# Cross-attention, expert-gated attention, second cross-attention, and a top-8 expert feed-forward layer

A Trainium2 kernel in raw Bass, and a series of changes to it. Each change is traced through the code, then its result is given.

`setup` loads weights, builds constants and starts 16 zero fills of `k.table_in`; a loop of two passes then prepares keys and values for the second cross-attention in `context_c`. A loop over the four batches follows: `attention_a` loads `k.x` and scatters the normalised rows that the previous pass left in `k.xr` to the slots in `k.slot`, and `route` normalises the new `k.x` into `k.xr` and picks slots for it. `experts` scatters the last batch and runs 32 experts through a ring of six SBUF slots: sync loads, tensor transposes and multiplies, scalar copies and applies Silu, vector multiplies and reads out, scalar stores to `k.table_out`. `combine` gathers eight rows per token and adds them with their weights. Semaphores order the engines, and `k.scattered`, made outside `k.sem`, counts fills and scatters over the whole kernel.

## The inputs

The reference program's inputs, by name, type and shape:

~~~text
x: float32 [4, 512, 256]
ctx_1024: float32 [4, 1601, 256]
mask_Bx1xSxS2_ik1: int32 [4, 1, 512, 1601]
L0_xattn_Wq: float32 [256, 256]
L0_xattn_bq: float32 [256]
L0_xattn_Wk: float32 [256, 256]
L0_xattn_bk: float32 [256]
L0_xattn_Wv: float32 [256, 256]
L0_xattn_bv: float32 [256]
L0_ffn_w_q: float32 [256, 512]
L0_ffn_w_k: float32 [256, 512]
L0_ffn_w_gate: float32 [256, 64]
L0_ffn_value_experts: float32 [8, 8, 256, 64]
L0_ffn_output_experts: float32 [8, 8, 64, 256]
L1_xattn_wq_w: float32 [256, 256]
L1_xattn_wq_b: float32 [256]
L1_xattn_wk_w: float32 [256, 256]
L1_xattn_wk_b: float32 [256]
L1_xattn_wv_w: float32 [256, 256]
L1_xattn_wv_b: float32 [256]
L1_xattn_fo_w: float32 [256, 256]
L1_xattn_fo_b: float32 [256]
L1_ffn_gate_weight: float32 [32, 256]
L1_ffn_gate_up_proj: float32 [32, 384, 256]
L1_ffn_down_proj: float32 [32, 256, 192]
~~~

## The kernel

This version passes the check below. Parts that the changes do not touch are left out, as marked.

~~~python
from contextlib import ExitStack, contextmanager
import numpy as np
import concourse.bass as bass
from concourse import mybir
ALU = mybir.AluOpType
ACT = mybir.ActivationFunctionType
AX_X = mybir.AxisListType.X
F32 = mybir.dt.float32
BF16 = mybir.dt.bfloat16
I32 = mybir.dt.int32
P = 128
NB, S, D = 4, 512, 256
SK = 1601
NT = S // P
NC = D // P
NKT = -(-SK // P)
KW = [min(P, SK - P * i) for i in range(NKT)]
BANK = 512
NKC = -(-SK // BANK)
KC = [min(BANK, SK - BANK * i) for i in range(NKC)]
EPS = 1e-5
SCALE_A = float(D) ** -0.5
HB, DB, EB = 8, 64, 8
SCALE_B = float(DB) ** -0.5
NJ = EB // 2
HC, DC = 16, 16
SCALE_C = float(D) ** -0.5
NG, GH = 4, 4
NS = 3
VW = 32
TERMS = [(0, 0), (0, 1), (0, 2), (1, 0), (1, 1), (2, 0)]
KROWS = len(TERMS) * DC
MASKED = -1e20
ED, KD = 32, 8
CAP, FD = 256, 192
NSLOT = ED * CAP
NE = 6
ZFILL = NSLOT // S
TWO_ONES = float(np.array(0x3F803F80, np.uint32).view(np.float32))
class Build:
    def __init__(self, nc, ctx):
        self.nc, self.ctx = nc, ctx
        self.sems = []
    def sb(self, ctx, name, shape, dt=F32):
        return ctx.enter_context(self.nc.sbuf_tensor(name, shape, dt))
    def sem(self, name):
        s = self.ctx.enter_context(self.nc.semaphore(name))
        self.sems.append(s)
        return s
# ... lines 50 to 67 left out
def norm_vector(v, k, n, x, xn):
    for t in range(NT):
        v.bn_stats(k.stats[:, t, :], x[:, t, :]).then_inc(n.stats, 1)
    for t in range(NT):
        v.wait_ge(n.stats, t + 1)
        v.bn_aggr(k.mv[:, t, :], k.stats[:, t, :]).then_inc(n.aggr, 1)
    v.wait_ge(n.std, 1)
    v.reciprocal(k.rstd[:, :], k.std[:, :]).then_inc(n.rstd, 1)
    v.wait_ge(n.rstd, 1)
    for t in range(NT):
        v.tensor_scalar(xn[:, t, :], x[:, t, :], k.mv[:, t, 0:1], k.rstd[:, t:t + 1],
                        ALU.subtract, ALU.mult).then_inc(n.normed, 1)
def norm_scalar(act, k, n):
    act.wait_ge(n.aggr, NT)
    k.nc.scalar.activation(k.std[:, :], k.mv[:, :, 1], ACT.Sqrt, bias=k.eps[:, 0:1]).then_inc(n.std, 1)
def norm_tensor(pe, k, n, xn):
    for t in range(NT):
        pe.wait_ge(n.normed, t + 1)
        for c in range(NC):
            mm = pe.transpose(k.ps[:, c, t * P:(t + 1) * P], xn[:, t, c * P:(c + 1) * P], k.ident[:, :])
    mm.then_inc(n.turned, 1)
def turned_scalar(act, k, n, xT):
    act.wait_ge(n.turned, 1)
    k.nc.scalar.copy(xT[:, 0, :], k.ps[:, 0, :]).then_inc(n.xT_a, 1)
def turned_vector(v, k, n, xT):
    v.wait_ge(n.turned, 1)
    v.tensor_copy(xT[:, 1, :], k.ps[:, 1, :]).then_inc(n.xT_v, 1)
# ... lines 95 to 97 left out
def setup(k, A):
# ... lines 99 to 101 left out
    with nc.Block(no_gpsimd_drain=True) as block:
        @block.gpsimd
        def _(g):
            g.wait_ge(zeros_done, 2)
            for i in range(ZFILL):
                g.dma_start(k.table_in.rearrange("(i p t) d -> i p t d", i=ZFILL, p=P)[i], k.xr[:, :, :]).then_inc(k.scattered, 16)
            g.memset(k.ident[:, :], 0.0).then_inc(ones_done, 1)
            g.memset(k.identb[:, :], 0.0).then_inc(ones_done, 1)
            g.memset(k.causal[:, :], 0.0).then_inc(ones_done, 1)
            g.memset(k.sel[:, :, :], 0.0).then_inc(ones_done, 1)
            g.memset(k.onesb[:, :], 1.0).then_inc(ones_done, 1)
            g.memset(k.before[:, :], 0.0).then_inc(ones_done, 1)
            g.wait_ge(ones_done, 6)
            g.affine_select(out=k.before[:, :], in_=k.before[:, :], compare_op=ALU.is_ge, fill=1.0, base=0,
                            pattern=[[-1, P]], channel_multiplier=1).then_inc(sel_done, 1)
            for m in (k.ident, k.identb):
                g.affine_select(out=m[:, :], in_=m[:, :], compare_op=ALU.not_equal, fill=1.0, base=0,
                                pattern=[[-1, P]], channel_multiplier=1).then_inc(sel_done, 1)
            g.affine_select(out=k.causal[:, :], in_=k.causal[:, :], compare_op=ALU.is_ge, fill=MASKED, base=0,
                            pattern=[[-1, P]], channel_multiplier=1).then_inc(sel_done, 1)
            for part in range(3):
                g.wait_ge(sel_done, 4 + part)
                v = k.sel[:, :, :].rearrange("p j (a i) -> p j a i", a=2)
                g.affine_select(out=v, in_=v, compare_op=ALU.not_equal, fill=1.0, base=-EB * part,
                                pattern=[[-2, NJ], [-1, 2], [0, DB]], channel_multiplier=1).then_inc(sel_done, 1)
            g.wait_ge(sel_done, 7)
        @block.vector
        def _(v):
            v.memset(k.xr[:, :, :], 0.0).then_inc(zeros_done, 1)
            v.memset(k.slot[:, :], NSLOT).then_inc(zeros_done, 1)
            v.memset(k.eps[:, :], EPS).then_inc(eps_done, 1)
            for e in range(EB):
                v.memset(k.desc[:, e:e + 1], float(EB - e)).then_inc(eps_done, 1)
            v.memset(k.gp[:, :, :], 0.0).then_inc(eps_done, 1)
            for i in range(KD):
                v.memset(k.number[:, i:i + 1], float(i + 1)).then_inc(eps_done, 1)
            for e in range(ED):
                v.memset(k.base[:, e:e + 1], float(CAP * e - NSLOT)).then_inc(eps_done, 1)
            v.memset(k.carry[:, :], 0.0).then_inc(eps_done, 1)
        @block.sync
        def _(sp):
            n = 0
            for dst, src in k.weights(A):
                sp.dma_start(dst, src).then_inc(loaded, 16)
                n += 1
            sp.wait_ge(loaded, 16 * n)
def scatter_rows(g, k):
    for t in range(NT):
        for i in range(KD):
            j = t * KD + i
            g.indirect_dma_start(out=k.table_in[:, :], out_offset=bass.IndirectOffsetOnAxis(
                ap=k.slot[:, j:j + 1], axis=0), in_=k.xr[:, t, :], in_offset=None,
                bounds_check=NSLOT - 1, oob_is_err=False).then_inc(k.scattered, 16)
def attention_a(k, A, b):
    k.ld_vx, k.ld_ox = k.sem("ld_vx"), k.sem("ld_ox")
    nc, ps = k.nc, k.ps
    n = NormSems(k, "na")
    (ld_x, ld_ctxT, ld_ctx, q_mm, q_ev, qk_mm, qk_ev, kb_mm, kb_ev, s_mm, top, top2, bias, exped, turned,
     pt_v, pt_a, pv_mm, o_ev, f_mm, f_ev, rsum, xb_done) = (
        k.sem("a_" + x) for x in (
            "ld_x", "ld_ctxT", "ld_ctx", "q_mm", "q_ev", "qk_mm", "qk_ev", "kb_mm", "kb_ev", "s_mm", "top", "top2",
            "bias", "exp", "turned", "pt_v", "pt_a", "pv_mm", "o_ev", "f_mm", "f_ev", "rsum", "xb"))
    with ExitStack() as own:
        ctxN = k.sb(own, "ctxN", [P, NKT, D])
# ... lines 166 to 177 left out
        def _(sp):
            sp.dma_start(k.x[:, :, :], A["x"][bass.ds(b, 1)].rearrange("a (t p) d -> p (a t) d", p=P)).then_inc(ld_x, 16)
            sp.dma_start(ctxT[:, :, :], A["ctxT"][bass.ds(b, 1)].rearrange("a (c p) s -> p (a c) s", p=P)).then_inc(ld_ctxT, 16)
            sp.dma_start(ctxN[:, 0:NKT - 1, :], A["ctx"][bass.ds(b, 1), 0:P * (NKT - 1)].rearrange(
                "a (t p) d -> p (a t) d", p=P)).then_inc(ld_ctx, 16)
            sp.dma_start(ctxN[0:KW[-1], NKT - 1, :], A["ctx"][bass.ds(b, 1), P * (NKT - 1):SK].rearrange(
                "a p d -> p (a d)")).then_inc(ld_ctx, 16)
            for c in range(NC):
                sp.dma_start(k.vxB[:, c], A["B_vx"][c * P:(c + 1) * P].rearrange("p h n -> p h n")).then_inc(k.ld_vx, 16)
            for a in range(2):
                for h in range(0, HB, 4):
                    sp.dma_start(k.oxB[a * DB:(a + 1) * DB, h:h + 4], A["B_ox"][h:h + 4, :, a].rearrange(
                        "h j p n -> p h j n")).then_inc(k.ld_ox, 16)
        @block.gpsimd
        def _(g):
            g.wait_ge(ld_x, 16)
            g.tensor_tensor(xb[:, :, :], k.x[:, :, :], k.bvA[:, :].unsqueeze(1).to_broadcast([P, NT, D]),
                            ALU.add).then_inc(xb_done, 1)
            scatter_rows(g, k)
        @block.tensor
        def _(pe):
            norm_tensor(pe, k, n, k.xn)
            turned_wait(pe, n)
            for m in range(NC):
                for c in range(NC):
                    mm = pe.matmul(ps[:, 2 + m, :], k.wqA[:, c, m * P:(m + 1) * P], k.xT[:, c, :],
                                   start=c == 0, stop=c == NC - 1)
                mm.then_inc(q_mm, 1)
# ... lines 206 to 227 left out
            def turn(t):
                pe.wait_ge(exped, t + 1)
                for g in range(NKC):
                    if (t, g) == (0, 0):
                        pe.wait_ge(qk_ev, NC)
                    if g % 2 == 0 and 2 * t + g // 2 > 0:
                        pe.wait_ge(pt_v, 2 * t + g // 2)
                    if g % 2 == 1 and 2 * t + g // 2 > 0:
                        pe.wait_ge(pt_a, 2 * t + g // 2)
                    for i in range(4 * g, min(4 * g + 4, NKT)):
                        mm = pe.transpose(ps[0:KW[i], 4 + g % 2, (i - 4 * g) * P:(i - 4 * g + 1) * P],
                                          prob[:, t % 2, i * P:i * P + KW[i]], k.ident[:, :])
                    mm.then_inc(turned, 1)
            def context(t):
# ... lines 242 to 269 left out
        def _(act):
            norm_scalar(act, k, n)
            turned_scalar(act, k, n, k.xT)
            for m in range(NC):
                act.wait_ge(q_mm, m + 1)
                nc.scalar.activation(qT[:, m, :], ps[:, 2 + m, :], ACT.Identity,
                                     bias=k.bqA[:, m:m + 1]).then_inc(q_ev, 1)
            for i in range(NT + 1):
                if i < NT:
                    act.wait_ge(bias, i + 1)
                    if i >= 2:
                        act.wait_ge(turned, NKC * (i - 1))
                    nc.scalar.activation(prob[:, i % 2, :], ps[:, 0:4, :].rearrange("p a n -> p (a n)")[:, 0:SK],
                                         ACT.Exp, bias=mx[:, 2, i:i + 1], scale=SCALE_A,
                                         accum_out=rs[:, 0, i:i + 1]).then_inc(exped, 1)
                if i >= 1:
                    t = i - 1
                    for g in (1, 3):
                        act.wait_ge(turned, NKC * t + g + 1)
                        w = min(4, NKT - 4 * g)
                        rows = P if w == 4 else KW[-1]
                        nc.scalar.copy(pT[0:rows, 4 * g:4 * g + w, :],
                                       ps[0:rows, 4 + g % 2, 0:w * P].rearrange("p (a n) -> p a n", n=P)).then_inc(pt_a, 1)
                    act.wait_ge(pv_mm, t + 1)
                    nc.scalar.copy(oT[:, :, :].rearrange("p c n -> p (c n)"), ps[:, 6, 0:D]).then_inc(o_ev, 1)
        @block.vector
        def _(v):
# ... lines 297 to 313 left out
            for i in range(NT + 2):
                if i < NT:
# ... lines 316 to 321 left out
                    v.tensor_scalar(mx[:, 2, i:i + 1], mx[:, 1, i:i + 1], kb[:, i:i + 1], -SCALE_A, ALU.subtract,
                                    ALU.mult).then_inc(bias, 1)
                if i >= 2:
                    finish(i - 2)
# ... lines 326 to 331 left out
def attention_b(k, A, b):
# ... lines 333 to 340 left out
    SC = [(1, 384), (2, 0), (1, 0), (0, 0)]
    ORDER = [3, 1, 0, 2]
    DONE = [1, 2, 4, 4]
    OFF = [0, 512, 896, 1152]
    POFF = [0, P, 3 * P, 6 * P]
# ... lines 346 to 365 left out
        def _(g):
            g.memset(qz[:, :, :], 0.0).then_inc(zero_q, 1)
            for u in range(HB * NT):
                h, t = u // NT, u % NT
                g.wait_ge(val_sum, u + 1)
                g.tensor_copy(val[:, t, h, 1, :], val[:, t, h, 0, :]).then_inc(val_two, 1)
# ... lines 372 to 411 left out
            def turn(h):
                pe.wait_ge(exped, NT * (h + 1))
                for g, blocks in enumerate(([(t, 0) for t in range(4)], [(t, 1) for t in range(1, 4)],
                                            [(2, 2), (3, 2), (3, 3)])):
                    if g < 2 and h >= 1:
                        pe.wait_ge(ev_v, 6 * (h - 1) + 5 + g)
                    if g == 2:
                        pe.wait_ge(ev_a, 2 * h + 1)
                    for a, (t, i) in enumerate(blocks):
                        mm = pe.transpose(ps[:, 3 + g % 2, a * P:(a + 1) * P],
                                          prob[:, h % 2, POFF[t] + i * P:POFF[t] + (i + 1) * P], k.ident[:, :])
                    mm.then_inc(turned, 1)
# ... lines 424 to 592 left out
def context_c(k, A, b):
# ... lines 594 to 597 left out
    with ExitStack() as own:
# ... lines 599 to 605 left out
        def _(sp):
            for r in range(2):
                sp.dma_start(ctxT[:, r], A["ctxT"][bass.ds(2 * b + r, 1)].rearrange("a (c p) s -> p (a c) s", p=P)).then_inc(ld_ctxT[r], 16)
            for r in range(2):
                for m in range(NC):
                    sp.wait_ge(split_k, 4 * (NC * r + m + 1))
                    sp.dma_start(k.k_parts[bass.ds(2 * b + r, 1), :, m * P:(m + 1) * P, :].rearrange("a i p s -> p (a i) s"),
                                 k3[:, r, :, m, :]).then_inc(stored, 16)
                sp.wait_ge(v_ev, NKT * (r + 1))
                sp.dma_start(k.v_all[bass.ds(2 * b + r, 1), :, 0:NKT - 1].rearrange("a p t d -> p (a t) d"),
                             vf[:, r, 0:NKT - 1]).then_inc(stored, 16)
                sp.dma_start(k.v_all[bass.ds(2 * b + r, 1), 0:KW[-1], NKT - 1].rearrange("a p d -> p (a d)"),
                             vf[0:KW[-1], r, NKT - 1]).then_inc(stored, 16)
            sp.wait_ge(stored, 16 * 2 * (NC + 2))
        @block.tensor
        def _(pe):
            for r in range(2):
                pe.wait_ge(ld_ctxT[r], 16)
                for m in range(NC):
                    for i in range(NKC):
                        if r + m:
                            pe.wait_ge(k_ev, NKC * (NC * r + m - 1) + i + 1)
                        for c in range(NC):
                            mm = pe.matmul(ps[:, i, 0:KC[i]], k.wkC[:, c, m * P:(m + 1) * P],
                                           ctxT[:, r, c, i * BANK:i * BANK + KC[i]], start=c == 0, stop=c == NC - 1)
                        mm.then_inc(k_mm, 1)
                for i in range(NKT):
                    n = NKT * r + i
                    if n >= 4:
                        pe.wait_ge(v_ev, n - 3)
                    for c in range(NC):
                        mm = pe.matmul(ps[0:KW[i], 4 + n % 4, 0:D], ctxT[:, r, c, i * P:i * P + KW[i]], k.wvC[:, c, :],
                                       start=c == 0, stop=c == NC - 1)
                    mm.then_inc(v_mm, 1)
        @block.scalar
        def _(act):
            for r in range(2):
                for m in range(NC):
                    if r:
                        act.wait_ge(split_k, 4 * (m + 1) - 2)
                    for i in range(NKC):
                        act.wait_ge(k_mm, NKC * (NC * r + m) + i + 1)
                        nc.scalar.activation(kf[:, m, i * BANK:i * BANK + KC[i]], ps[:, i, 0:KC[i]], ACT.Identity,
                                             bias=k.bkC[:, m:m + 1]).then_inc(k_ev, 1)
        @block.vector
        def _(v):
            at = 0
            for r in range(2):
                for m in range(NC):
                    v.wait_ge(k_ev, NKC * (NC * r + m + 1))
                    if at >= 8:
                        v.wait_ge(split_k, at - 4)
                    at = split3(v, split_k, at, kf[:, m, :], [k3[:, r, i, m, :] for i in range(3)], rest[:, m % 2, :])
                for i in range(NKT):
                    n = NKT * r + i
                    v.wait_ge(v_mm, n + 1)
                    v.tensor_tensor(vf[0:KW[i], r, i, :], ps[0:KW[i], 4 + n % 4, 0:D], k.bvC[0:KW[i], :], ALU.add).then_inc(v_ev, 1)
def attention_c(k, A, b):
# ... lines 664 to 666 left out
    ld_maskT = [k.sem(f"c_ld_maskT{i}") for i in range(2)]
    (ld_v, v_ev, q_mm, q_ev, split_q, stored, biasN, biasT, tail) = (
        k.sem("c_" + x) for x in ("ld_v", "v_ev", "q_mm", "q_ev", "split_q", "stored", "biasN", "biasT", "tail"))
    ld_k = [k.sem(f"d_ld_k{i}") for i in range(NS)]
    ld_q = [k.sem(f"d_ld_q{i}") for i in range(NS)]
# ... lines 672 to 676 left out
    NU = NT * GH * NKC
    with ExitStack() as own:
# ... lines 679 to 705 left out
        def _(sp):
            def load_k(g):
                for r, (i, j) in enumerate(TERMS):
                    sp.dma_start(kS[r * DC:(r + 1) * DC, g % NS, :, 0:SK], k.k_parts[bass.ds(b, 1), i, g * GH * DC:(g + 1) * GH * DC].rearrange(
                        "a (h d) s -> d (a h) s", d=DC)).then_inc(ld_k[g % NS], 16)
            def load_maskN(t):
                sp.dma_start(rawN[:, t % 2, :], A["mask"][bass.ds(b, 1), t * P:(t + 1) * P].rearrange(
                    "a p s -> p (a s)")).then_inc(ld_maskN[t % 2], 16)
            load_maskN(0)
            load_k(0)
            sp.wait_ge(stored, 16)
            load_maskN(1)
            sp.dma_start(vf[:, 0:NKT - 1, :], k.v_all[bass.ds(b, 1), :, 0:NKT - 1, :].rearrange("a p t d -> p (a t) d")).then_inc(ld_v, 16)
            sp.dma_start(vf[0:KW[-1], NKT - 1, :], k.v_all[bass.ds(b, 1), 0:KW[-1], NKT - 1, :].rearrange("a p d -> p (a d)")).then_inc(ld_v, 16)
            for t in range(2, NT):
                sp.wait_ge(biasN, t - 1)
                load_maskN(t)
            for j, (i, w) in enumerate(pairs):
                if j >= 2:
                    sp.wait_ge(biasT, j - 1)
                rows = KW[i + w - 1]
                sp.dma_start(rawT[0:rows, j % 2, 0:w, :], A["maskT"][bass.ds(b, 1), i * P:i * P + (w - 1) * P + rows].rearrange(
                    "a (w p) s -> p (a w) s", w=w)).then_inc(ld_maskT[j % 2], 16)
            for g in range(1, NS):
                load_k(g)
                load_q(sp, g)
            for g in range(NG):
                sp.wait_ge(m_row, g + 1)
                for i in range(3):
                    sp.dma_start(qS[KROWS + i:KROWS + i + 1, g % NS, :, :],
                                 mrow[i * GH:(i + 1) * GH, :]).then_inc(ld_m, 16)
                if g >= 1 and g + NS - 1 < NG:
                    sp.wait_ge(s_mm, 2 * NKT * g)
                    load_k(g + NS - 1)
                    load_q(sp, g + NS - 1)
            sp.wait_ge(f_ev, NT)
            sp.dma_start(k.x_mid[bass.ds(b, 1)].rearrange("a (t p) d -> p (a t) d", p=P), k.x[:, :, :]).then_inc(saved, 16)
            sp.wait_ge(saved, 16)
        @block.gpsimd
        def _(g):
            for i in range(NS):
                g.memset(kS[KROWS:KROWS + 3, i, :, :].rearrange("p h s -> p (h s)").bitcast(F32), TWO_ONES).then_inc(ones, 1)
            g.wait_ge(ones, NS)
            g.tensor_tensor(xb[:, :, :], k.x[:, :, :], k.boC[:, :].unsqueeze(1).to_broadcast([P, NT, D]),
                            ALU.add).then_inc(xb_done, 1)
            g.memset(vaug[:, :, :, DC:DC + 1], 1.0).then_inc(tail, 1)
            g.memset(vaug[:, :, :, DC + 1:VW], 0.0).then_inc(tail, 1)
            for j, (i, w) in enumerate(pairs):
                g.wait_ge(ld_maskT[j % 2], 16 * (j // 2 + 1))
                g.tensor_scalar(maskT[0:KW[i], i:i + w, :], rawT[0:KW[i], j % 2, 0:w, :], 0.0, MASKED, ALU.is_equal,
                                ALU.mult).then_inc(biasT, 1)
        @block.tensor
        def _(pe):
# ... lines 759 to 793 left out
            def values(g, i, between):
                w = KW[i]
                pe.wait_ge(exped, 2 * (NKT * g + i) + 2)
                if g == 0 and i == 0:
                    pe.wait_ge(tail, 2)
                    pe.wait_ge(v_ev, 2)
                if g >= 1 and i == 0:
                    pe.wait_ge(acc_ev, g)
                for h in range(GH):
                    mm = pe.matmul(ps[VW * h:VW * (h + 1), 4, :], vaug[0:w, i, GH * g + h, :],
                                   prob[0:w, i % 2, h, :], start=i == 0, stop=i == NKT - 1)
                    if h % 2:
                        between()
                mm.then_inc(pv_mm, 1)
            def turn_out(g):
                pe.wait_ge(acc_ev, g + 1)
                pe.wait_ge(m_row, min(g + 2, NG))
                if g >= 1:
                    pe.wait_ge(o_nat, g)
                for t in range(NT):
                    mm = pe.transpose(ps[:, 7, t * P:(t + 1) * P], acc[:, t * P:(t + 1) * P], k.ident[:, :])
                mm.then_inc(acc_turned, 1)
            norm_tensor(pe, k, n, k.xn)
# ... lines 817 to 842 left out
            for t in range(NT):
# ... lines 844 to 846 left out
                for c in range(NC):
                    mm = pe.transpose(ps[:, c, t * P:(t + 1) * P], oN[:, t, c * P:(c + 1) * P], k.ident[:, :])
            mm.then_inc(o_turned, 1)
            pe.wait_ge(oT_a, 1)
# ... lines 851 to 859 left out
        def _(act):
            norm_scalar(act, k, n)
            turned_scalar(act, k, n, k.xT)
            for m in range(NC):
                act.wait_ge(q_mm, m + 1)
                nc.scalar.activation(qf[:, m, :], ps[:, 2 + m, :], ACT.Identity,
                                     bias=k.bqC[:, m:m + 1]).then_inc(q_ev, 1)
            act.wait_ge(split_q, 4)
            act.dma_start(k.q_parts.rearrange("i (c p) s -> p i c s", p=P), q3[:, :, :, :]).then_inc(stored, 16)
            act.wait_ge(stored, 16)
            load_q(act, 0)
            act.wait_ge(ld_v, 32)
# ... lines 872 to 891 left out
        def _(v):
# ... lines 893 to 922 left out
                                o[:, :, :, 0:DC], rec[:, :, :].unsqueeze(3).to_broadcast([P, NT, GH, DC]),
                                ALU.mult).then_inc(o_nat, 1)
            norm_vector(v, k, n, k.x, k.xn)
            turned_vector(v, k, n, k.xT)
            def bias(t):
                v.wait_ge(ld_maskN[t % 2], 16 * (t // 2 + 1))
                v.tensor_scalar(maskN[:, t, :], rawN[:, t % 2, :], 0.0, MASKED, ALU.is_equal,
                                ALU.mult).then_inc(biasN, 1)
            bias(0)
            v.wait_ge(q_ev, NC)
            split3(v, split_q, 0, qf[:, :, :], [q3[:, i, :, :] for i in range(3)], rest)
            for t in range(1, NT):
                bias(t)
            v.wait_ge(biasN, NT)
            v.wait_ge(split_q, 4)
            maxima(0)
            for g in range(NG):
                if g + 1 < NG:
                    maxima(g + 1)
            outputs(NG - 2)
            outputs(NG - 1)
# ... lines 944 to 949 left out
def route(k, A, b):
# ... lines 951 to 956 left out
    with ExitStack() as own:
        logit = k.sb(own, "r_logit", [P, NT, ED])
        lmax = k.sb(own, "r_lmax", [P, NT])
        e = k.sb(own, "r_e", [P, NT, ED])
        best = k.sb(own, "r_best", [P, NT, KD])
        rest = k.sb(own, "r_rest", [P, NT, ED])
        sel = k.sb(own, "r_sel", [P, NT, ED])
# ... lines 964 to 969 left out
        pos = k.sb(own, "r_pos", [P, NT, ED])
        hot = k.sb(own, "r_hot", [P, NT, KD, ED])
        prod = k.sb(own, "r_prod", [P, NT, KD, ED])
        slotf = k.sb(own, "r_slotf", [P, NT * KD])
        wk = k.sb(own, "r_wk", [P, NT * KD])
        block = own.enter_context(nc.Block())
        @block.tensor
        def _(pe):
            norm_tensor(pe, k, n, k.xr)
            turned_wait(pe, n)
            for t in range(NT):
                for c in range(NC):
                    mm = pe.matmul(ps[:, 2, t * ED:(t + 1) * ED], k.xT[:, c, t * P:(t + 1) * P], k.wgD[:, c, :],
                                   start=c == 0, stop=c == NC - 1)
            mm.then_inc(l_mm, 1)
            pe.wait_ge(picked, 2)
            for t in range(NT + 1):
                for i in range(min(t, NT)):
                    mm = pe.matmul(ps[:, 3, t * ED:(t + 1) * ED], k.onesb[:, :], selb[:, i, :], start=i == 0,
                                   stop=t == NT and i == NT - 1)
                if t < NT:
                    mm = pe.matmul(ps[:, 3, t * ED:(t + 1) * ED], k.before[:, :], selb[:, t, :], start=t == 0, stop=True)
            mm.then_inc(counted, 1)
        @block.scalar
        def _(act):
            norm_scalar(act, k, n)
            turned_scalar(act, k, n, k.xT)
            act.wait_ge(l_sub, 1)
            nc.scalar.activation(e[:, :, :], logit[:, :, :], ACT.Exp).then_inc(exped, 1)
        @block.vector
        def _(v):
            norm_vector(v, k, n, k.x, k.xr)
            turned_vector(v, k, n, k.xT)
            wide = [P, NT, ED]
            v.wait_ge(l_mm, 1)
            lps = ps[:, 2, 0:NT * ED].rearrange("p (t e) -> p t e", e=ED)
            v.tensor_reduce(lmax[:, :], lps, AX_X, ALU.max).then_inc(l_top, 1)
            v.wait_ge(l_top, 1)
            v.tensor_tensor(logit[:, :, :], lps, lmax[:, :].unsqueeze(2).to_broadcast(wide), ALU.subtract).then_inc(l_sub, 1)
            v.wait_ge(exped, 1)
            for t in range(NT):
# ... lines 1011 to 1031 left out
            v.wait_ge(step, m + 1)
            four = [P, NT, KD, ED]
            v.tensor_tensor(hot[:, :, :, :], z[:, :, :].unsqueeze(2).to_broadcast(four),
                            k.number[:, :].unsqueeze(1).unsqueeze(3).to_broadcast(four), ALU.is_equal).then_inc(step, 1)
# ... lines 1036 to 1039 left out
            v.tensor_tensor(k.carry[:, :], k.carry[:, :], ps[:, 3, NT * ED:(NT + 1) * ED], ALU.add).then_inc(step, 1)
            v.tensor_scalar(ok[:, :, :], pos[:, :, :], float(CAP), None, ALU.is_lt).then_inc(step, 1)
            v.tensor_tensor(c0[:, :, :] if z is not c0 else c1[:, :, :], pos[:, :, :],
                            k.base[:, :].unsqueeze(1).to_broadcast(wide), ALU.add).then_inc(step, 1)
# ... lines 1044 to 1058 left out
            v.tensor_reduce(wk[:, :], prod[:, :, :, :].rearrange("p t k e -> p (t k) e"), AX_X, ALU.add).then_inc(slotted, 1)
        @block.sync
        def _(sp):
            sp.wait_ge(slotted, 2)
            sp.dma_start(k.slots[bass.ds(b, 1)].rearrange("a p j -> p (a j)"), k.slot[:, :]).then_inc(saved, 16)
            sp.dma_start(k.choice_w[bass.ds(b, 1)].rearrange("a p j -> p (a j)"), wk[:, :]).then_inc(saved, 16)
            sp.wait_ge(saved, 32)
def experts(k, A):
    nc, ps = k.nc, k.ps
    ld = [k.sem(f"e_ld{i}") for i in range(NE)]
    (turned, bT_ev, g_mm, u_mm, silu, h_done, d_mm, o_ev, zero_row, zero_stored) = (
        k.sem("e_" + x) for x in ("turned", "bT_ev", "g_mm", "u_mm", "silu", "h", "d_mm", "o_ev", "zero_row", "zero_stored"))
    stored = [k.sem(f"e_stored{i}") for i in range(2)]
    FH = FD // 2
    with ExitStack() as own:
        up = k.sb(own, "e_up", [P, NE, NC, 2 * FD])
        down = k.sb(own, "e_down", [FH, NE, 2, D])
        buf = k.sb(own, "e_buf", [P, NE, 2, D])
        bT = k.sb(own, "e_bT", [P, 2, NC, CAP])
        sg = k.sb(own, "e_sg", [FH, 2, 2, CAP])
        hT = k.sb(own, "e_hT", [FH, 2, 2, CAP])
        o = k.sb(own, "e_o", [P, 2, 2, D])
        zrow = k.sb(own, "e_zrow", [1, D])
        block = own.enter_context(nc.Block())
        @block.gpsimd
        def _(g):
            scatter_rows(g, k)
        @block.sync
        def _(sp):
            for e in range(ED):
                if e >= NE:
                    sp.wait_ge(d_mm, e - NE + 1)
                i = e % NE
                sp.dma_start(up[:, i], A["D_up"][e]).then_inc(ld[i], 16)
                sp.dma_start(down[:, i], A["D_down"][e]).then_inc(ld[i], 16)
                if e == 0:
                    sp.wait_ge(k.scattered, 16 * ZFILL + 16 * NT * KD * (NB + 1))
                sp.dma_start(buf[:, i], k.table_in[e * CAP:(e + 1) * CAP].rearrange("(p s) d -> p s d", p=P)).then_inc(ld[i], 16)
        @block.tensor
        def _(pe):
            def turn(e):
                pe.wait_ge(ld[e % NE], 48 * (e // NE + 1))
                if e >= 2:
                    pe.wait_ge(bT_ev, e - 1)
                for c in range(NC):
                    for s in range(2):
                        mm = pe.transpose(ps[:, e % 2, c * CAP + s * P:c * CAP + (s + 1) * P],
                                          buf[:, e % NE, s, c * P:(c + 1) * P], k.ident[:, :])
                mm.then_inc(turned, 1)
            def out_of(e):
                pe.wait_ge(h_done, e + 1)
                if e >= 2:
                    pe.wait_ge(o_ev, e - 1)
                for s in range(2):
                    for j in range(2):
                        mm = pe.matmul(ps[:, 6 + e % 2, s * D:(s + 1) * D], hT[:, e % 2, j, s * P:(s + 1) * P],
                                       down[:, e % NE, j, :], start=j == 0, stop=j == 1)
                mm.then_inc(d_mm, 1)
            turn(0)
            for e in range(ED):
                if e + 1 < ED:
                    turn(e + 1)
                pe.wait_ge(bT_ev, e + 1)
                if e >= 2:
                    pe.wait_ge(h_done, e - 1)
                for part, done in ((0, g_mm), (1, u_mm)):
                    for j in range(2):
                        for c in range(NC):
                            mm = pe.matmul(ps[0:FH, 2 + 2 * part + e % 2, j * CAP:(j + 1) * CAP],
                                           up[:, e % NE, c, part * FD + j * FH:part * FD + (j + 1) * FH],
                                           bT[:, e % 2, c, :], start=c == 0, stop=c == NC - 1)
                    mm.then_inc(done, 1)
                if e >= 1:
                    out_of(e - 1)
            out_of(ED - 1)
        @block.scalar
        def _(act):
            act.wait_ge(zero_row, 1)
            act.dma_start(k.table_out[NSLOT:NSLOT + 1, :], zrow[:, :]).then_inc(zero_stored, 16)
            def store(e):
                act.wait_ge(o_ev, e + 1)
                act.dma_start(k.table_out[e * CAP:(e + 1) * CAP].rearrange("(p s) d -> p s d", p=P),
                              o[:, e % 2]).then_inc(stored[e % 2], 16)
            for e in range(ED):
                act.wait_ge(turned, e + 1)
                if e >= 2:
                    act.wait_ge(u_mm, e - 1)
                nc.scalar.copy(bT[:, e % 2].rearrange("p c s -> p (c s)"), ps[:, e % 2, :]).then_inc(bT_ev, 1)
                if e >= 2:
                    store(e - 2)
                act.wait_ge(g_mm, e + 1)
                if e >= 2:
                    act.wait_ge(h_done, e - 1)
                nc.scalar.activation(sg[:, e % 2].rearrange("p c s -> p (c s)"), ps[0:FH, 2 + e % 2, :],
                                     ACT.Silu).then_inc(silu, 1)
            store(ED - 2)
            store(ED - 1)
            for i in range(2):
                act.wait_ge(stored[i], 16 * (ED // 2))
            act.wait_ge(zero_stored, 16)
        @block.vector
        def _(v):
            v.memset(zrow[:, :], 0.0).then_inc(zero_row, 1)
            def read_out(e):
                v.wait_ge(d_mm, e + 1)
                if e >= 2:
                    v.wait_ge(stored[e % 2], 16 * (e // 2))
                v.tensor_copy(o[:, e % 2].rearrange("p s d -> p (s d)"), ps[:, 6 + e % 2, :]).then_inc(o_ev, 1)
            for e in range(ED):
                v.wait_ge(silu, e + 1)
                v.wait_ge(u_mm, e + 1)
                if e >= 2:
                    v.wait_ge(d_mm, e - 1)
                v.tensor_tensor(hT[:, e % 2].rearrange("p c s -> p (c s)"), sg[:, e % 2].rearrange("p c s -> p (c s)"),
                                ps[0:FH, 4 + e % 2, :], ALU.mult).then_inc(h_done, 1)
                if e >= 1:
                    read_out(e - 1)
            read_out(ED - 1)
def combine(k, out):
    nc = k.nc
    NTT = NB * NT
    ld_x = [k.sem(f"g_x{i}") for i in range(2)]
    stored = [k.sem(f"g_out{i}") for i in range(2)]
    ld_w, acc = k.sem("g_ld_w"), k.sem("g_acc")
    with ExitStack() as own:
        slot = k.sb(own, "g_slot", [P, NB, NT * KD], I32)
        wk = k.sb(own, "g_wk", [P, NB, NT * KD])
        rows = k.sb(own, "g_rows", [P, 2, KD, D])
        x = k.sb(own, "g_x", [P, 2, D])
        block = own.enter_context(nc.Block())
# ... lines 1189 to 1191 left out
        def _(sp):
            sp.dma_start(slot[:, :, :], k.slots.rearrange("b p j -> p b j")).then_inc(ld_w, 16)
            sp.dma_start(wk[:, :, :], k.choice_w.rearrange("b p j -> p b j")).then_inc(ld_w, 16)
            for t in range(NTT + 1):
                if t < NTT:
                    if t >= 2:
                        sp.wait_ge(stored[t % 2], 16 * (t // 2))
                    sp.dma_start(x[:, t % 2, :], xt[t]).then_inc(ld_x[t % 2], 16)
                if t >= 1:
                    sp.wait_ge(acc, KD * t)
                    sp.dma_start(ot[t - 1], x[:, (t - 1) % 2, :]).then_inc(stored[(t - 1) % 2], 16)
            for i in range(2):
                sp.wait_ge(stored[i], 16 * (NTT // 2))
        @block.gpsimd
        def _(g):
            g.wait_ge(ld_w, 32)
            for t in range(NTT):
                if t >= 2:
                    g.wait_ge(acc, KD * (t - 1))
                for i in range(KD):
                    j = (t % NT) * KD + i
                    g.indirect_dma_start(out=rows[:, t % 2, i, :], out_offset=None, in_=k.table_out[:, :],
                                         in_offset=bass.IndirectOffsetOnAxis(ap=slot[:, t // NT, j:j + 1], axis=0),
                                         bounds_check=NSLOT, oob_is_err=False).then_inc(k.gathered[t % 2], 16)
        @block.vector
        def _(v):
            v.wait_ge(ld_w, 32)
            for t in range(NTT):
                v.wait_ge(ld_x[t % 2], 16 * (t // 2 + 1))
                v.wait_ge(k.gathered[t % 2], 16 * KD * (t // 2 + 1))
                for i in range(KD):
                    j = (t % NT) * KD + i
                    if i:
                        v.wait_ge(acc, KD * t + i)
                    v.scalar_tensor_tensor(out=x[:, t % 2, :], in0=rows[:, t % 2, i, :], scalar=wk[:, t // NT, j:j + 1],
                                           in1=x[:, t % 2, :], op0=ALU.mult, op1=ALU.add).then_inc(acc, 1)
class Row(Build):
    def __init__(self, nc, ctx):
        super().__init__(nc, ctx)
        def sb(name, shape, dt=F32):
            return self.sb(ctx, name, shape, dt)
        def dram(name, shape, dt):
            return nc.dram_tensor(name, shape, dt, kind="Internal").ap()
        self.ps = ctx.enter_context(nc.psum_tensor("ps", [P, 8, BANK], F32))
        self.ident = sb("ident", [P, P])
        self.identb = sb("identb", [P, P], BF16)
        self.causal = sb("causal", [P, P], BF16)
# ... lines 1239 to 1255 left out
        self.q_parts = dram("q_parts", [3, D, S], BF16)
        self.k_parts = dram("k_parts", [NB, 3, D, SK], BF16)
        self.v_all = dram("v_all", [NB, P, NKT, D], F32)
        self.x_mid = dram("x_mid", [NB, S, D], F32)
        self.table_in = dram("table_in", [NSLOT, D], F32)
        self.table_out = dram("table_out", [NSLOT + 1, D], F32)
        self.slots = dram("slots", [NB, P, NT * KD], I32)
        self.choice_w = dram("choice_w", [NB, P, NT * KD], F32)
        self.onesb = sb("onesb", [P, P], BF16)
        self.before = sb("before", [P, P], BF16)
        self.number = sb("number", [P, KD])
        self.base = sb("base", [P, ED])
        self.carry = sb("carry", [P, ED])
        self.wgD = sb("wgD", [P, NC, ED])
        self.xr = sb("xr", [P, NT, D])
        self.slot = sb("slot", [P, NT * KD], I32)
        self.scattered = ctx.enter_context(nc.semaphore("scattered"))
        self.gathered = [ctx.enter_context(nc.semaphore(f"gathered{i}")) for i in range(2)]
# ... lines 1274 to 1282 left out
def program(nc, A, out):
    with ExitStack() as whole:
        k = Row(nc, whole)
        with k.semaphores():
            setup(k, A)
        with nc.Fori(0, NB // 2) as b:
            with k.semaphores():
                context_c(k, A, b)
        with nc.Fori(0, NB) as b:
            with k.semaphores(), ExitStack() as second:
                k.vxB = k.sb(second, "vxB", [P, NC, HB, EB * DB])
# ... lines 1294 to 1302 left out
def layouts(i):
    import numpy as _np
    c = _np.ascontiguousarray
    vx, ox = _np.asarray(i["L0_ffn_value_experts"]), _np.asarray(i["L0_ffn_output_experts"])
    ctx, mask = _np.asarray(i["ctx_1024"]), _np.asarray(i["mask_Bx1xSxS2_ik1"])[:, 0]
    T = lambda x: _np.asarray(x).T
    cols = lambda x: _np.asarray(x).reshape(-1, 128).T
    a = {
        "x": i["x"], "ctx": ctx, "ctxT": ctx.transpose(0, 2, 1), "mask": mask, "maskT": mask.transpose(0, 2, 1),
        "A_wq": i["L0_xattn_Wq"], "A_wkT": T(i["L0_xattn_Wk"]), "A_wv": i["L0_xattn_Wv"],
        "A_bq": cols(i["L0_xattn_bq"]), "A_bk": cols(i["L0_xattn_bk"]), "A_bv": i["L0_xattn_bv"],
        "B_wq": i["L0_ffn_w_q"], "B_wk": i["L0_ffn_w_k"], "B_wg": i["L0_ffn_w_gate"],
        "B_vx": vx.transpose(2, 1, 0, 3).reshape(256, 8, 512),
        "B_ox": ox.transpose(1, 0, 2, 3).reshape(8, 4, 2, 64, 256),
        "C_wq": T(i["L1_xattn_wq_w"]), "C_wk": T(i["L1_xattn_wk_w"]), "C_wv": T(i["L1_xattn_wv_w"]),
        "C_wo": T(i["L1_xattn_fo_w"]), "C_bq": cols(i["L1_xattn_wq_b"]), "C_bk": cols(i["L1_xattn_wk_b"]),
        "C_bv": i["L1_xattn_wv_b"], "C_bo": i["L1_xattn_fo_b"],
        "D_wg": T(i["L1_ffn_gate_weight"]),
        "D_up": _np.asarray(i["L1_ffn_gate_up_proj"]).transpose(0, 2, 1).reshape(32, 2, 128, 384).transpose(0, 2, 1, 3),
        "D_down": _np.asarray(i["L1_ffn_down_proj"]).transpose(0, 2, 1).reshape(32, 2, 96, 256).transpose(0, 2, 1, 3),
    }
    return {n: c(_np.asarray(x)) for n, x in a.items()}
def kernel(**inputs):
    import concourse.bacc as _bacc
    from concourse.bass_utils import run_bass_kernel_spmd as _run
    nc = _bacc.Bacc("TRN2", target_bir_lowering=False, num_devices=1)
    arrays, A = {}, {}
    for name, a in layouts(inputs).items():
        arrays[f"in_{name}"] = a
        A[name] = nc.dram_tensor(f"in_{name}", a.shape, mybir.dt.from_np(a.dtype), kind="ExternalInput").ap()
    out = nc.dram_tensor("out_0", (NB, S, D), F32, kind="ExternalOutput").ap()
    program(nc, A, out)
    r = _run(nc, [arrays], core_ids=[0])
    return r.results[0]["out_0"]
~~~

## The check

Each version is built for the chip and then run in the instruction-level simulator with its race detector on. The run must end, and the outputs must be finite and agree with the reference within bounds. A version can fail by a data race (a PSUM bank conflict among them), a semaphore race, a deadlock, NaN or inf, wrong values, a read of memory that it has not written, or a refusal by the build. The simulator fills memory that was never written with NaN and refuses most reads of bytes that still belong to an earlier tile.

## Change 1, to the kernel above

~~~diff
--- before.py
+++ after.py
@@ -145,7 +145,8 @@
                 sp.dma_start(dst, src).then_inc(loaded, 16)
                 n += 1
             sp.wait_ge(loaded, 16 * n)
-def scatter_rows(g, k):
+def scatter_rows(g, k, b):
+    g.wait_ge(k.scattered, 16 * ZFILL + b * (16 * NT * KD))
     for t in range(NT):
         for i in range(KD):
             j = t * KD + i
@@ -193,7 +194,7 @@
             g.wait_ge(ld_x, 16)
             g.tensor_tensor(xb[:, :, :], k.x[:, :, :], k.bvA[:, :].unsqueeze(1).to_broadcast([P, NT, D]),
                             ALU.add).then_inc(xb_done, 1)
-            scatter_rows(g, k)
+            scatter_rows(g, k, b)
         @block.tensor
         def _(pe):
             norm_tensor(pe, k, n, k.xn)
@@ -998,6 +999,7 @@
             nc.scalar.activation(e[:, :, :], logit[:, :, :], ACT.Exp).then_inc(exped, 1)
         @block.vector
         def _(v):
+            v.wait_ge(k.scattered, 16 * ZFILL + (b + 1) * (16 * NT * KD))
             norm_vector(v, k, n, k.x, k.xr)
             turned_vector(v, k, n, k.xT)
             wide = [P, NT, ED]
@@ -1082,7 +1084,7 @@
         block = own.enter_context(nc.Block())
         @block.gpsimd
         def _(g):
-            scatter_rows(g, k)
+            scatter_rows(g, k, NB)
         @block.sync
         def _(sp):
             for e in range(ED):
@@ -1144,8 +1146,6 @@
                 if e >= 2:
                     act.wait_ge(u_mm, e - 1)
                 nc.scalar.copy(bT[:, e % 2].rearrange("p c s -> p (c s)"), ps[:, e % 2, :]).then_inc(bT_ev, 1)
-                if e >= 2:
-                    store(e - 2)
                 act.wait_ge(g_mm, e + 1)
                 if e >= 2:
                     act.wait_ge(h_done, e - 1)
~~~

The change makes scatter_rows wait on k.scattered, adds a k.scattered wait ahead of norm_vector in route, and takes the store(e - 2) call out of the scalar loop of experts. Two things are to be checked: whether stored[e % 2] reaches every count that read_out and the closing waits ask for, and whether k.scattered reaches the count that route waits for in each pass of b.

The scalar loop now holds no `store` call; `store(ED - 2)` and `store(ED - 1)` stand after it. `read_out(2)` waits for `stored[0]` at 16, and the one DMA left that adds to `stored[0]` is `store(30)`, behind all 32 scalar passes. The closing wait wants 256 there, and only 16 can ever come.

Vector meets `read_out(2)` in its pass e = 3, just after the fourth `h_done`, and stops with `h_done` at 4. Tensor finishes `out_of(3)`, for which `o_ev` at 2 suffices, so `d_mm` is 4. It issues the matmuls of e = 5, bringing `g_mm` to 6, and stops in `out_of(4)` at `h_done` 5. Scalar copies `bT` for e = 6 and stops at `g_mm` 7. Vector waits for scalar, scalar for tensor, tensor for vector.

For `k.scattered`, 16 fills give 256 and each pass adds 32 * 16 = 512. `scatter_rows` asks for 256 + 512b, and `route` for 256 + 512(b + 1), which the pass's own scatters complete. That count is reachable; the circle in `experts` never opens.

Verdict: it deadlocks.

Result: the version deadlocked.

~~~text
DeadlockException: Deadlock detected!
simulate(): machine quiescent with 6 timeline(s) still parked — deadlock:
  Core 0: PE waits for DVE, DVE waits for ACT, ACT waits for PE.
  The program has branches, so an instruction said to be still to come may never run.
  Core 0: PE is stuck at I-5689 (EventSemaphore, just before kernel.py:1116): e_h (Sem186) is 4 and must be >= 5. DVE I-6492 (TensorTensor, kernel.py:1172) would add 1, but comes 2 instructions after I-6488, where DVE is stuck; 27 more instructions would add to it.
  Core 0: DVE is stuck at I-6488 (TensorCopy, kernel.py:1166): e_stored0 (Sem181) is 0 and must be >= 16. ACT I-6459 (DMACopy, kernel.py:1142) would add 16, but comes 102 instructions after I-6306, where ACT is stuck.
[cut]
~~~

## Change 2, to the kernel above

This one passes the check and is taken as given; some later changes start from it.

~~~diff
--- before.py
+++ after.py
@@ -34,7 +34,6 @@
 ED, KD = 32, 8
 CAP, FD = 256, 192
 NSLOT = ED * CAP
-NE = 6
 ZFILL = NSLOT // S
 TWO_ONES = float(np.array(0x3F803F80, np.uint32).view(np.float32))
 class Build:
@@ -145,7 +144,8 @@
                 sp.dma_start(dst, src).then_inc(loaded, 16)
                 n += 1
             sp.wait_ge(loaded, 16 * n)
-def scatter_rows(g, k):
+def scatter_rows(g, k, b):
+    g.wait_ge(k.scattered, 16 * ZFILL + b * (16 * NT * KD))
     for t in range(NT):
         for i in range(KD):
             j = t * KD + i
@@ -193,7 +193,7 @@
             g.wait_ge(ld_x, 16)
             g.tensor_tensor(xb[:, :, :], k.x[:, :, :], k.bvA[:, :].unsqueeze(1).to_broadcast([P, NT, D]),
                             ALU.add).then_inc(xb_done, 1)
-            scatter_rows(g, k)
+            scatter_rows(g, k, b)
         @block.tensor
         def _(pe):
             norm_tensor(pe, k, n, k.xn)
@@ -1065,15 +1065,15 @@
             sp.wait_ge(saved, 32)
 def experts(k, A):
     nc, ps = k.nc, k.ps
-    ld = [k.sem(f"e_ld{i}") for i in range(NE)]
+    ld = [k.sem(f"e_ld{i}") for i in range(3)]
     (turned, bT_ev, g_mm, u_mm, silu, h_done, d_mm, o_ev, zero_row, zero_stored) = (
         k.sem("e_" + x) for x in ("turned", "bT_ev", "g_mm", "u_mm", "silu", "h", "d_mm", "o_ev", "zero_row", "zero_stored"))
     stored = [k.sem(f"e_stored{i}") for i in range(2)]
     FH = FD // 2
     with ExitStack() as own:
-        up = k.sb(own, "e_up", [P, NE, NC, 2 * FD])
-        down = k.sb(own, "e_down", [FH, NE, 2, D])
-        buf = k.sb(own, "e_buf", [P, NE, 2, D])
+        up = k.sb(own, "e_up", [P, 3, NC, 2 * FD])
+        down = k.sb(own, "e_down", [FH, 3, 2, D])
+        buf = k.sb(own, "e_buf", [P, 3, 2, D])
         bT = k.sb(own, "e_bT", [P, 2, NC, CAP])
         sg = k.sb(own, "e_sg", [FH, 2, 2, CAP])
         hT = k.sb(own, "e_hT", [FH, 2, 2, CAP])
@@ -1082,13 +1082,13 @@
         block = own.enter_context(nc.Block())
         @block.gpsimd
         def _(g):
-            scatter_rows(g, k)
+            scatter_rows(g, k, NB)
         @block.sync
         def _(sp):
             for e in range(ED):
-                if e >= NE:
-                    sp.wait_ge(d_mm, e - NE + 1)
-                i = e % NE
+                if e >= 3:
+                    sp.wait_ge(d_mm, e - 2)
+                i = e % 3
                 sp.dma_start(up[:, i], A["D_up"][e]).then_inc(ld[i], 16)
                 sp.dma_start(down[:, i], A["D_down"][e]).then_inc(ld[i], 16)
                 if e == 0:
@@ -1097,13 +1097,13 @@
         @block.tensor
         def _(pe):
             def turn(e):
-                pe.wait_ge(ld[e % NE], 48 * (e // NE + 1))
+                pe.wait_ge(ld[e % 3], 48 * (e // 3 + 1))
                 if e >= 2:
                     pe.wait_ge(bT_ev, e - 1)
                 for c in range(NC):
                     for s in range(2):
                         mm = pe.transpose(ps[:, e % 2, c * CAP + s * P:c * CAP + (s + 1) * P],
-                                          buf[:, e % NE, s, c * P:(c + 1) * P], k.ident[:, :])
+                                          buf[:, e % 3, s, c * P:(c + 1) * P], k.ident[:, :])
                 mm.then_inc(turned, 1)
             def out_of(e):
                 pe.wait_ge(h_done, e + 1)
@@ -1112,7 +1112,7 @@
                 for s in range(2):
                     for j in range(2):
                         mm = pe.matmul(ps[:, 6 + e % 2, s * D:(s + 1) * D], hT[:, e % 2, j, s * P:(s + 1) * P],
-                                       down[:, e % NE, j, :], start=j == 0, stop=j == 1)
+                                       down[:, e % 3, j, :], start=j == 0, stop=j == 1)
                 mm.then_inc(d_mm, 1)
             turn(0)
             for e in range(ED):
@@ -1125,7 +1125,7 @@
                     for j in range(2):
                         for c in range(NC):
                             mm = pe.matmul(ps[0:FH, 2 + 2 * part + e % 2, j * CAP:(j + 1) * CAP],
-                                           up[:, e % NE, c, part * FD + j * FH:part * FD + (j + 1) * FH],
+                                           up[:, e % 3, c, part * FD + j * FH:part * FD + (j + 1) * FH],
                                            bT[:, e % 2, c, :], start=c == 0, stop=c == NC - 1)
                     mm.then_inc(done, 1)
                 if e >= 1:
@@ -1140,12 +1140,12 @@
                 act.dma_start(k.table_out[e * CAP:(e + 1) * CAP].rearrange("(p s) d -> p s d", p=P),
                               o[:, e % 2]).then_inc(stored[e % 2], 16)
             for e in range(ED):
+                if e >= 2:
+                    store(e - 2)
                 act.wait_ge(turned, e + 1)
                 if e >= 2:
                     act.wait_ge(u_mm, e - 1)
                 nc.scalar.copy(bT[:, e % 2].rearrange("p c s -> p (c s)"), ps[:, e % 2, :]).then_inc(bT_ev, 1)
-                if e >= 2:
-                    store(e - 2)
                 act.wait_ge(g_mm, e + 1)
                 if e >= 2:
                     act.wait_ge(h_done, e - 1)
~~~

## Change 3, on top of change 2

~~~diff
--- before.py
+++ after.py
@@ -998,6 +998,7 @@
             nc.scalar.activation(e[:, :, :], logit[:, :, :], ACT.Exp).then_inc(exped, 1)
         @block.vector
         def _(v):
+            v.wait_ge(k.scattered, 16 * ZFILL + (b + 1) * (16 * NT * KD))
             norm_vector(v, k, n, k.x, k.xr)
             turned_vector(v, k, n, k.xT)
             wide = [P, NT, ED]
@@ -1089,11 +1090,11 @@
                 if e >= 3:
                     sp.wait_ge(d_mm, e - 2)
                 i = e % 3
-                sp.dma_start(up[:, i], A["D_up"][e]).then_inc(ld[i], 16)
-                sp.dma_start(down[:, i], A["D_down"][e]).then_inc(ld[i], 16)
+                sp.dma_start(up[:, i], A["D_up"][e].rearrange("(c p) f -> p c f", p=P)).then_inc(ld[i], 16)
+                sp.dma_start(down[:, i], A["D_down"][e].rearrange("(j f) d -> f j d", f=FH)).then_inc(ld[i], 16)
                 if e == 0:
                     sp.wait_ge(k.scattered, 16 * ZFILL + 16 * NT * KD * (NB + 1))
-                sp.dma_start(buf[:, i], k.table_in[e * CAP:(e + 1) * CAP].rearrange("(p s) d -> p s d", p=P)).then_inc(ld[i], 16)
+                sp.dma_start(buf[:, i], k.table_in[e * CAP:(e + 1) * CAP].rearrange("(s p) d -> p s d", p=P)).then_inc(ld[i], 16)
         @block.tensor
         def _(pe):
             def turn(e):
@@ -1137,7 +1138,7 @@
             act.dma_start(k.table_out[NSLOT:NSLOT + 1, :], zrow[:, :]).then_inc(zero_stored, 16)
             def store(e):
                 act.wait_ge(o_ev, e + 1)
-                act.dma_start(k.table_out[e * CAP:(e + 1) * CAP].rearrange("(p s) d -> p s d", p=P),
+                act.dma_start(k.table_out[e * CAP:(e + 1) * CAP].rearrange("(s p) d -> p s d", p=P),
                               o[:, e % 2]).then_inc(stored[e % 2], 16)
             for e in range(ED):
                 if e >= 2:
@@ -1318,8 +1319,8 @@
         "C_wo": T(i["L1_xattn_fo_w"]), "C_bq": cols(i["L1_xattn_wq_b"]), "C_bk": cols(i["L1_xattn_wk_b"]),
         "C_bv": i["L1_xattn_wv_b"], "C_bo": i["L1_xattn_fo_b"],
         "D_wg": T(i["L1_ffn_gate_weight"]),
-        "D_up": _np.asarray(i["L1_ffn_gate_up_proj"]).transpose(0, 2, 1).reshape(32, 2, 128, 384).transpose(0, 2, 1, 3),
-        "D_down": _np.asarray(i["L1_ffn_down_proj"]).transpose(0, 2, 1).reshape(32, 2, 96, 256).transpose(0, 2, 1, 3),
+        "D_up": _np.asarray(i["L1_ffn_gate_up_proj"]).transpose(0, 2, 1),
+        "D_down": _np.asarray(i["L1_ffn_down_proj"]).transpose(0, 2, 1),
     }
     return {n: c(_np.asarray(x)) for n, x in a.items()}
 def kernel(**inputs):
~~~

The change moves the D_up and D_down reordering from layouts into the load patterns, regroups k.table_in and k.table_out rows as (s p), and adds a k.scattered wait in route. Two things are to be checked: whether up and down receive the elements that the matmuls index, and whether the load of buf and the store of o map each table row to the same place.

`D_up` is now [32, 256, 384] and the load reads it as `"(c p) f -> p c f"`, so `up[p, i, c]` receives row 128c + p. The removed `reshape(32, 2, 128, 384).transpose(0, 2, 1, 3)` put that same row at (p, c). `D_down` is [32, 192, 256]; `"(j f) d -> f j d"` with `FH` = 96 puts row 96j + f at `down[f, i, j]`, again what the removed reshape by 2 and 96 gave. The reordering is on the DRAM side, and each destination still leads with its partition.

The load of `buf` now places table row 128s + p at (p, s). `turn` and scalar's copy put that row in column 128s + p of `bT`, the matmuls keep it as a column of `hT`, and `out_of` takes columns s * P to (s + 1) * P, so row p of block s returns at `o[p, s]`. The store uses the same `"(s p) d -> p s d"`, so each row returns to its own index, which `combine` gathers.

`route` waits for 256 + 512(b + 1): 16 fills, issued by `setup`, and 32 scatters for each of b + 1 passes, issued by `attention_a` up to this pass.

Verdict: it passes the check.

Result: the version passed the check.

## Change 4, to the kernel above

~~~diff
--- before.py
+++ after.py
@@ -145,7 +145,8 @@
                 sp.dma_start(dst, src).then_inc(loaded, 16)
                 n += 1
             sp.wait_ge(loaded, 16 * n)
-def scatter_rows(g, k):
+def scatter_rows(g, k, b):
+    g.wait_ge(k.scattered, 16 * ZFILL + b * (16 * NT * KD))
     for t in range(NT):
         for i in range(KD):
             j = t * KD + i
@@ -193,7 +194,7 @@
             g.wait_ge(ld_x, 16)
             g.tensor_tensor(xb[:, :, :], k.x[:, :, :], k.bvA[:, :].unsqueeze(1).to_broadcast([P, NT, D]),
                             ALU.add).then_inc(xb_done, 1)
-            scatter_rows(g, k)
+            scatter_rows(g, k, b)
         @block.tensor
         def _(pe):
             norm_tensor(pe, k, n, k.xn)
@@ -998,6 +999,7 @@
             nc.scalar.activation(e[:, :, :], logit[:, :, :], ACT.Exp).then_inc(exped, 1)
         @block.vector
         def _(v):
+            v.wait_ge(k.scattered, 16 * ZFILL + (b + 1) * (16 * NT * KD))
             norm_vector(v, k, n, k.x, k.xr)
             turned_vector(v, k, n, k.xT)
             wide = [P, NT, ED]
@@ -1082,7 +1084,7 @@
         block = own.enter_context(nc.Block())
         @block.gpsimd
         def _(g):
-            scatter_rows(g, k)
+            scatter_rows(g, k, NB)
         @block.sync
         def _(sp):
             for e in range(ED):
@@ -1140,12 +1142,12 @@
                 act.dma_start(k.table_out[e * CAP:(e + 1) * CAP].rearrange("(p s) d -> p s d", p=P),
                               o[:, e % 2]).then_inc(stored[e % 2], 16)
             for e in range(ED):
+                if e >= 2:
+                    store(e - 2)
                 act.wait_ge(turned, e + 1)
                 if e >= 2:
                     act.wait_ge(u_mm, e - 1)
                 nc.scalar.copy(bT[:, e % 2].rearrange("p c s -> p (c s)"), ps[:, e % 2, :]).then_inc(bT_ev, 1)
-                if e >= 2:
-                    store(e - 2)
                 act.wait_ge(g_mm, e + 1)
                 if e >= 2:
                     act.wait_ge(h_done, e - 1)
~~~

The change makes scatter_rows wait on k.scattered, adds a k.scattered wait ahead of norm_vector in route, and issues store(e - 2) before the wait on turned in experts. Two things are to be checked: whether o_ev can reach e - 1 before the scalar engine copies bT for expert e, and whether k.scattered reaches each awaited count in every pass of b and in experts.

Scalar's pass e opens with `store(e - 2)`, which waits for `o_ev` at e - 1, given by `read_out(e - 2)`. Vector makes that call in pass e - 1, after its product for e - 1. The product needs `silu` at e, which scalar issued in pass e - 1, `u_mm` at e, and `d_mm` at e - 2. The call itself needs `d_mm` at e - 1, from `out_of(e - 2)`, which ends tensor's pass e - 1, and the store of e - 4, issued at scalar's pass e - 2.

Tensor's pass e - 1 asks for `bT_ev` at no more than e, and the copy for e - 1 gave that. No step needs the copy for e, so `o_ev` gets there. Each parity still gets 16 stores, the 256 that the closing waits ask for.

`k.scattered` gets 256 from the 16 fills that `setup` issues before pass 0. In pass b, `scatter_rows` asks for 256 + 512b, then adds 32 * 16 = 512, and `route` asks for exactly that sum. `experts` passes `NB`: it waits for 2304 and adds 512, which meets sync's 2816.

Verdict: it passes the check.

Result: the version passed the check.

## Change 5, on top of change 3

~~~diff
--- before.py
+++ after.py
@@ -929,9 +929,10 @@
                 v.tensor_scalar(maskN[:, t, :], rawN[:, t % 2, :], 0.0, MASKED, ALU.is_equal,
                                 ALU.mult).then_inc(biasN, 1)
             bias(0)
+            bias(1)
             v.wait_ge(q_ev, NC)
             split3(v, split_q, 0, qf[:, :, :], [q3[:, i, :, :] for i in range(3)], rest)
-            for t in range(1, NT):
+            for t in range(2, NT):
                 bias(t)
             v.wait_ge(biasN, NT)
             v.wait_ge(split_q, 4)
~~~

The change runs bias(1) on the vector engine directly after bias(0), ahead of the q_ev wait and split3, and starts the later loop at 2. Two things are to be checked: whether ld_maskN[1] can reach 16 without any work that the vector engine does after bias(1), and whether each rawN slot is reloaded only after the bias call that reads it.

`bias(1)` starts with `v.wait_ge(ld_maskN[t % 2], 16 * (t // 2 + 1))`, which for t = 1 is `ld_maskN[1]` at 16. The only load that adds to it before t = 3 is `load_maskN(1)`, and in the sync program that call stands behind `sp.wait_ge(stored, 16)`. `stored` gets its 16 from scalar's DMA of `q3` to `k.q_parts`, which stands behind `act.wait_ge(split_q, 4)`. `split_q` is handed to `split3`, the vector call that fills `q3`, and that call now comes after `bias(1)`.

So vector waits in `bias(1)` for sync's load, sync waits for scalar's store, scalar waits for `split_q` at 4, and `split_q` waits for vector. `ld_maskN[1]`, `stored` and `split_q` all stay at 0.

The slots of `rawN` are safe by count: `load_maskN(2)` waits for `biasN` at 1, after `bias(0)` has read slot 0, and `load_maskN(3)` for `biasN` at 2, after `bias(1)`. The calls still run in the order 0, 1, 2, 3. Sync never gets as far as those reloads.

Verdict: it deadlocks.

Result: the version deadlocked.

~~~text
DeadlockException: Deadlock detected!
simulate(): machine quiescent with 19 timeline(s) still parked — deadlock:
  core 0 I-2735: parked on SemWait { wait: SyncWait { sync_type: semaphore, id: 200, ant_name: Some("c_ld_maskT0"), wait_mode: sem_ge_imm, wait_value: Some(16), wait_reg: None }, receive_overhead_ns: 35 }
  core 0 I-2737: parked on DeviceAcquire { device: Engine { engine: Pool, component: WAIT_STAGE }, role: OTHER, parts: DeviceParts { mask: 65535, mode: 0 } }
  core 0 I-2739: parked on DeviceAcquire { device: Engine { engine: Pool, component: WAIT_STAGE }, role: OTHER, parts: DeviceParts { mask: 65535, mode: 0 } }
  core 0 I-2741: parked on DeviceAcquire { device: Engine { engine: Pool, component: WAIT_STAGE }, role: OTHER, parts: DeviceParts { mask: 65535, mode: 0 } }
[cut]
~~~

## Change 6, to the kernel above

~~~diff
--- before.py
+++ after.py
@@ -998,6 +998,7 @@
             nc.scalar.activation(e[:, :, :], logit[:, :, :], ACT.Exp).then_inc(exped, 1)
         @block.vector
         def _(v):
+            v.wait_ge(k.scattered, 16 * ZFILL + (b + 1) * (16 * NT * KD))
             norm_vector(v, k, n, k.x, k.xr)
             turned_vector(v, k, n, k.xT)
             wide = [P, NT, ED]
@@ -1103,7 +1104,7 @@
                 for c in range(NC):
                     for s in range(2):
                         mm = pe.transpose(ps[:, e % 2, c * CAP + s * P:c * CAP + (s + 1) * P],
-                                          buf[:, e % NE, s, c * P:(c + 1) * P], k.ident[:, :])
+                                          buf[:, e % 3, s, c * P:(c + 1) * P], k.ident[:, :])
                 mm.then_inc(turned, 1)
             def out_of(e):
                 pe.wait_ge(h_done, e + 1)
~~~

The change adds a k.scattered wait ahead of norm_vector in route and makes the transposes of turn in experts index buf by e % 3. Two things are to be checked: whether k.scattered reaches the awaited count in each pass of b, and whether the buf slot that turn reads is the one loaded for expert e under the ld semaphore it waits on.

The 16 zero fills in `setup` give `k.scattered` 256, and each call of `scatter_rows` adds 32 * 16 = 512. `attention_a` loads the `k.x` that `route` normalises, so b + 1 calls stand ahead of `route` in pass b. They give 256 + 512(b + 1), the awaited count.

In `experts`, `turn(3)` waits for `ld[3]` at 48 but reads `buf[:, 0]`. Sync still runs a ring of six: it refills slot 0 with expert 6 after `sp.wait_ge(d_mm, e - NE + 1)`, that is `d_mm` at 1. `out_of(0)` gives that count at the end of tensor's pass e = 1, while `turn(3)` opens pass e = 2. The wait therefore covers `turn(0)` and the matmuls of expert 0, but not `turn(3)`.

No other line keeps sync from writing expert 6 into `buf[:, 0]` while the transposes of `turn(3)` read it: a data race. There is a second fault, since slot 0 never holds the rows of expert 3, so its output would be wrong. Values are compared only after the run ends, and the unordered load is met first.

Verdict: it fails with a data race.

Result: the version failed with a data race.

~~~text
RaceCondition: Single-core race (core 0)
WRITE(e_buf) without proper synchronization with prior op READ(e_buf) which is PE instruction #6817, but this WRITE is only synchronized with PE instructions through #6816. The current op is SDMA packets on HWDGE queue of SP (qSPDynamicHW) engines 0,1,2,3,4,5,6,7,8,9,10,11,12,13,14,15 (#378 on engine 0).
Prior Instruction I-5603 :  PE Matmult wait:S[e_bT_ev]>=2 out=[dt.float32@ps_set+512:[[4096, 128], [1, 128]]] in=[dt.float32@ident_set:[[128, 128], [1, 128]], dt.float32@e_buf_set:[[3072, 128], [1, 128]]] start_tensor_calc=True stop_tensor_calc=True is_transpose=True tile_size=(128, 128) tile_position=(0, 0) 
[cut]
~~~

## Change 7, to the kernel above

~~~diff
--- before.py
+++ after.py
@@ -1097,13 +1097,13 @@
         @block.tensor
         def _(pe):
             def turn(e):
-                pe.wait_ge(ld[e % NE], 48 * (e // NE + 1))
+                pe.wait_ge(ld[e % 3], 48 * (e // 3 + 1))
                 if e >= 2:
                     pe.wait_ge(bT_ev, e - 1)
                 for c in range(NC):
                     for s in range(2):
                         mm = pe.transpose(ps[:, e % 2, c * CAP + s * P:c * CAP + (s + 1) * P],
-                                          buf[:, e % NE, s, c * P:(c + 1) * P], k.ident[:, :])
+                                          buf[:, e % 3, s, c * P:(c + 1) * P], k.ident[:, :])
                 mm.then_inc(turned, 1)
             def out_of(e):
                 pe.wait_ge(h_done, e + 1)
~~~

The change makes turn in experts wait on ld[e % 3] with counts based on e // 3 and read buf by e % 3. Two things are to be checked: whether the sync engine's loads bring ld[e % 3] to 48 * (e // 3 + 1) for every e, and whether the buf slot that turn reads holds the rows of expert e at that time.

Sync still loads expert e under `ld[e % NE]` with `NE` = 6, so each semaphore rises by 48 once in six experts. `turn` now expects a rise every three. `turn(3)` asks `ld[0]` for 96, which only the loads of expert 6 complete; those need `d_mm` at 1, and `out_of(0)` has run by then. `turn(4)` and `turn(5)` get their 96 from experts 7 and 8 in the same way.

`turn(6)` asks `ld[0]` for 144, and the third 48 belongs to expert 12. Tensor calls `turn(6)` at the head of pass e = 5, when `out_of(3)` has been the latest and `d_mm` is 4. Sync could load expert 9 at that count, but expert 10 needs `d_mm` at 5, and expert 12 comes later still. `out_of(4)`, which would give 5, stands behind `turn(6)` in pass 5. Tensor waits for sync with `ld[0]` at 96, and sync waits for tensor.

The buffer slot is a second fault: when `turn(3)` reads `buf[:, 0]`, its wait has just ensured that slot 0 holds the rows of expert 6. The engines stop before any output could be compared.

Verdict: it deadlocks.

Result: the version deadlocked.

~~~text
DeadlockException: Deadlock detected!
simulate(): machine quiescent with 5 timeline(s) still parked — deadlock:
  Core 0: SP waits for PE, PE waits for SP.
  The program has branches, so an instruction said to be still to come may never run.
  Core 0: SP is stuck at I-5466 (DMACopy, kernel.py:1092): e_d_mm (Sem185) is 4 and must be >= 5. PE I-5680 (Matmult, kernel.py:1114) would add 1, but comes 18 instructions after I-5660, where PE is stuck; 27 more instructions would add to it.
  Core 0: PE is stuck at I-5660 (EventSemaphore, just before kernel.py:1105): e_ld0 (Sem115) is 96 and must be >= 144. SP I-5474 (DMACopy, kernel.py:1092) would add 16, but comes 6 instructions after I-5466, where SP is stuck; 11 more instructions would add to it.
[cut]
~~~

## Change 8, on top of change 2

~~~diff
--- before.py
+++ after.py
@@ -34,6 +34,7 @@
 ED, KD = 32, 8
 CAP, FD = 256, 192
 NSLOT = ED * CAP
+NE = 6
 ZFILL = NSLOT // S
 TWO_ONES = float(np.array(0x3F803F80, np.uint32).view(np.float32))
 class Build:
@@ -998,6 +999,7 @@
             nc.scalar.activation(e[:, :, :], logit[:, :, :], ACT.Exp).then_inc(exped, 1)
         @block.vector
         def _(v):
+            v.wait_ge(k.scattered, 16 * ZFILL + (b + 1) * (16 * NT * KD))
             norm_vector(v, k, n, k.x, k.xr)
             turned_vector(v, k, n, k.xT)
             wide = [P, NT, ED]
~~~

The change defines the constant NE = 6 again and adds a k.scattered wait ahead of norm_vector in route. Two things are to be checked: whether the slot indices, buffer shapes and d_mm wait in experts agree on one ring depth, and whether k.scattered reaches 16 * ZFILL + (b + 1) * (16 * NT * KD) in each pass before route can go on.

In the version it starts from, `experts` uses the literal three: `up`, `down` and `buf` have three slots, `ld` has three semaphores, sync and tensor index by `e % 3`, and `turn` expects `48 * (e // 3 + 1)`. No line there reads `NE`, so defining it alters no index. Sync reloads a slot after `d_mm` reaches e - 2, which counts `out_of(e - 3)`, the last matmuls to use that slot. `turn(e + 1)` needs `d_mm` at e - 1, and `out_of(e - 2)` ended tensor's previous pass, so the ring of three turns.

`k.scattered` gets 256 from the 16 fills. `scatter_rows` in pass b waits for 256 + 512b, which those fills and b earlier calls supply, then issues 32 scatters of 16 each. `attention_a` loads the `k.x` that `route` normalises, so these scatters are issued ahead of `route`.

They need nothing from the `route` of their own pass in order to finish, and they bring the count to 256 + 512(b + 1). Vector then goes on to `norm_vector`. The semaphore comes from `nc.semaphore` directly, not from `k.sem`, and sync's 2816 in `experts` counts every pass.

Verdict: it passes the check.

Result: the version passed the check.
